# A change to a kernel

A Trainium2 kernel in raw Bass. Each change is traced through the code before it is run; then its result is given, and at the end why.

## The inputs

From the reference program:

~~~python
kernel_name = 'mk_seq_preln_d4_jaxref_r8_e7dad8'
~~~

The reference program's inputs, by name, type and shape:

~~~text
L0_attn_x: float32 [1, 2048, 128]
L0_attn_decay_logit: float32 [128]
L0_attn_W: float32 [128, 128]
L0_attn_b: float32 [128]
L0_attn_conv_w: float32 [128, 1, 5]
L0_attn_conv_b: float32 [128]
L0_ffn_gate_w: float32 [16, 128]
L0_ffn_w1: float32 [16, 128, 64]
L0_ffn_w3: float32 [16, 128, 64]
L0_ffn_w2: float32 [16, 64, 128]
L1_attn_W_qkv: float32 [128, 384]
L1_attn_ln_gamma: float32 [8]
L1_attn_ln_beta: float32 [8]
L1_attn_W_proj: float32 [128, 128]
L1_attn_b_proj: float32 [128]
L1_ffn_gate_w: float32 [16, 128]
L1_ffn_w_gate: float32 [16, 128, 64]
L1_ffn_w_up: float32 [16, 128, 64]
L1_ffn_w_down: float32 [16, 64, 128]
L1_ffn_ws_gate: float32 [128, 64]
L1_ffn_ws_up: float32 [128, 64]
L1_ffn_ws_down: float32 [64, 128]
L2_attn_W_qkva: float32 [384, 128]
L2_attn_gamma: float32 [128]
L2_ffn_Wg: float32 [128, 8]
L2_ffn_bg: float32 [8]
L2_ffn_W1: float32 [8, 128, 256]
L2_ffn_b1: float32 [8, 256]
L2_ffn_W2: float32 [8, 256, 128]
L2_ffn_b2: float32 [8, 128]
L3_attn_proj_mat: float32 [8, 128]
L3_attn_wq: float32 [128, 128]
L3_attn_bq: float32 [128]
L3_attn_wk: float32 [128, 128]
L3_attn_bk: float32 [128]
L3_attn_wv: float32 [128, 128]
L3_attn_bv: float32 [128]
L3_attn_wo: float32 [128, 128]
L3_attn_bo: float32 [128]
L3_attn_ln1_g: float32 [128]
L3_attn_ln1_b: float32 [128]
L3_attn_w1: float32 [128, 512]
L3_attn_b1: float32 [512]
L3_attn_w2: float32 [512, 128]
L3_attn_b2: float32 [128]
L3_attn_ln2_g: float32 [128]
L3_attn_ln2_b: float32 [128]
L3_ffn_W1: float32 [128, 512]
L3_ffn_b1: float32 [512]
L3_ffn_W2: float32 [512, 128]
L3_ffn_b2: float32 [128]
~~~

## The kernel

This version passes the check below. Parts that the changes do not touch are left out, as marked.

~~~python
from contextlib import ExitStack
import numpy as np
import concourse.bass as bass
from concourse import mybir
F32 = mybir.dt.float32
F32R = mybir.dt.float32r
U32 = mybir.dt.uint32
ALU = mybir.AluOpType
ACT = mybir.ActivationFunctionType
AX = mybir.AxisListType
P = 128
T = 2048
CH = 512
NC = T // CH
TL = CH // P
NH, HD = 16, 8
WIN = 64
TAPS = 5
# ... lines 19 to 22 left out
SPLIT = [
# ... lines 24 to 39 left out
MADE = [("wt0s", 128), ("taps", TAPS * 128), ("wqk1c", 256)]
# ... lines 41 to 46 left out
SPLIT_AT, _end = places([s_ for s_ in SPLIT if s_[0] in (
# ... lines 48 to 55 left out
SPLIT_AT = SPLIT_AT | _region_a | _over_a | _region_b | _over_b
# ... lines 57 to 79 left out
PIECES = pieces()
# ... lines 81 to 87 left out
FFN0 = Ffn("ffn0", 1, 1, 16, 8, "w1_0", "w3_0", "w2_0", ACT.Silu, 4, 8)
FFN1 = Ffn("ffn1", 3, 3, 16, 9, "wg1", "wu1", "wd1", ACT.Silu, 2, 8, 1, 8)
FFN2 = Ffn("ffn2", 5, 5, 8, 16, "w1_2", None, "w2_2", ACT.Relu, 2, 8, 2)
# ... lines 91 to 99 left out
    _f.dense = not _f.experts
    _f.lag = 2 if _f.dense else 3
ROUTED = {f.norm: f for f in FFNS if f.experts}
def build(nc, x_in, w_split, w_exact, w_raw, out):
    with ExitStack() as ctx:
# ... lines 105 to 108 left out
        def sem(name):
            return ctx.enter_context(nc.semaphore(name))
        X = sb("X", [P, NC * TL, P])
        Z = sb("Z", [P, NC * TL, P])
        PAD = TAPS // 2
        XH = sb("XH", [P, T + 2 * PAD], F32R)
        XL = sb("XL", [P, T + 2 * PAD], F32R)
        WH = sb("WH", [P, NSPLIT], F32R)
        WL = sb("WL", [P, NSPLIT], F32R)
# ... lines 118 to 124 left out
        S0 = sb("S0", [P, T])
        B = sb("B", [P, 12, CH])
        buf = [B[:, i, :] for i in range(12)]
        rbuf = [sb(f"rbuf{i}", [P, CH], F32R) for i in range(4)]
        VB = sb("VB", [P, TL, NH // 2, 2, 2, HD + 1])
        KVT = sb("KVT", [P, 2, 4, P])
        WM = sb("WM", [P, 4, P], F32R)
        small = sb("small", [P, 1024])
        IDX = sb("IDX", [P, TL, 8], U32)
        VEC = sb("VEC", [P, 32])
        GG, UU = (ctx.enter_context(nc.psum_tensor(name, [P, 2 * CH], F32)) for name in ("gate_banks", "up_banks"))
        G = [GG[:, 0:CH], GG[:, CH:2 * CH]]
        U = [UU[:, 0:CH], UU[:, CH:2 * CH]]
# ... lines 138 to 161 left out
        EQ = cut(TL * NH * 4)
# ... lines 163 to 165 left out
        wmean = cut(32)
        mhalf = VEC[:, 0:1]
        a_dec, one_minus_a, bias0 = VEC[:, 1:2], VEC[:, 2:3], VEC[:, 3:4]
# ... lines 169 to 172 left out
        zero = VEC[:, 16:17]
        def raw(name, a=0, n=None):
            o, w = RAW_AT[name]
            return WR[:, o + a:o + a + (w - a if n is None else n)]
        ident = raw("ident")
        x_loaded = [sem(f"x_loaded{c}") for c in range(NC)]
        raw_loaded = sem("raw_loaded")
        piece_loaded = [sem(f"piece_loaded{k}") for k in range(STAGES)]
        piece_ready = sem("piece_ready")
# ... lines 182 to 187 stand in the diff
        act_chain = sem("act_chain")
        pool_chain = sem("pool_chain")
        stats_ready = sem("stats_ready")
        rstd_ready = sem("rstd_ready")
        xn_ready = sem("xn_ready")
        norm_turned = sem("norm_turned")
        x32_ready = sem("x32_ready")
        xh_ready = sem("xh_ready")
# ... lines 196 to 207 left out
        y_full = sem("y_full")
# ... lines 209 to 220 left out
        s_high = sem("s_high")
        s_low = sem("s_low")
# ... lines 223 to 247 left out
        phase_weights = sem("phase_weights")
# ... lines 249 to 274 left out
        def chunk(ap2, c, pad=0):
            return ap2[:, bass.ds(c * CH + pad, CH)]
        def tiles(a3, c):
            return a3[:, bass.ds(c * TL, TL), :]
        def bcast(ap, shape):
            return ap.broadcast_to(shape)
# ... lines 281 to 288 left out
        def front_dve(v, chain, n, c, pos):
# ... lines 290 to 305 left out
            if pos == 1:
                v.wait_ge(rstd_ready, sbase + 1)
# ... lines 308 to 316 left out
                else:
                    i.then_inc(xn_ready, 1)
            if pos == 11 and n == 6:
                v.wait_ge(rstd_ready, sbase + 2)
# ... lines 321 to 323 left out
                i.then_inc(xn_ready, 1)
            if pos == 3:
                v.wait_ge(x32_ready, m + 1)
                nc.vector.tensor_copy(chunk(XH, c, PAD), X32[:, :]).then_inc(xh_ready, 1)
                v.wait_ge(xh_ready, m + 1)
                nc.vector.tensor_tensor(chunk(XL, c, PAD), X32[:, :], chunk(XH, c, PAD).bitcast(F32),
                                        ALU.subtract).then_inc(xl_ready, 1)
# ... lines 331 to 343 left out
            if pos == 5 and n != 3:
                v.wait_ge(logits_tok, r + 1)
                chain(nc.vector.tensor_reduce(rmax[:, :], Rv, AX.X, ALU.max))
                nc.vector.tensor_tensor(re, Rv, bcast(rmax[:, :].unsqueeze(2), [P, TL, E]),
                                        ALU.subtract).then_inc(shifted, 1)
# ... lines 349 to 357 left out
            if pos == 8:
# ... lines 359 to 364 left out
                nc.vector.tensor_reduce(RM[:, 0:TL * E], EQ[:, 0:TL * E * K].rearrange(
                    "p (a k) -> p a k", k=K), AX.X, ALU.add).then_inc(chosen, 1)
# ... lines 367 to 387 left out
        def front_pool(g, chain, n, c, pos):
            m = count(n, c)
            sbase = m + max(0, m - count(6, 0)) if n <= 6 else m + NC
            if pos == 0 or pos == 1 and n == 6:
                g.wait_ge(stats_ready, sbase + pos + 1)
                chain(nc.gpsimd.tensor_scalar(ve[:, :], mv[:, :, 1], 1.0, EPS, ALU.mult, ALU.add))
                i = nc.gpsimd.tensor_tensor(rs[:, :], ve[:, :], bcast(mhalf, [P, TL]), ALU.pow)
                if n == 4:
                    chain(i)
                    chain(nc.gpsimd.tensor_tensor(ss[:, :], rs[:, :], rs[:, :], ALU.mult))
                    chain(nc.gpsimd.tensor_tensor(ss[:, :], ss[:, :], mv[:, :, 1], ALU.mult))
                    chain(nc.gpsimd.tensor_scalar(ss[:, :], ss[:, :], float(P), 1e-24, ALU.mult, ALU.max))
                    chain(nc.gpsimd.tensor_tensor(rr[:, :], ss[:, :], bcast(mhalf, [P, TL]), ALU.pow))
                    i = nc.gpsimd.tensor_tensor(rs[:, :], rs[:, :], rr[:, :], ALU.mult)
                i.then_inc(rstd_ready, 1)
        def front_act(a, chain, n, c, pos):
            m = count(n, c)
            if pos == 2:
# ... lines 406 to 408 left out
                if n == 4:
                    nc.scalar.activation(X32[:, :], TN[:, :], ACT.Copy, scale=gam2).then_inc(x32_ready, 1)
                elif n in (6, 7):
                    g_, b_ = ("g1_3", "e1_3") if n == 6 else ("g2_3", "e2_3")
                    nc.scalar.activation(X32[:, :], TN[:, :], ACT.Identity, scale=raw(g_), bias=raw(b_))\
                        .then_inc(x32_ready, 1)
                else:
                    nc.scalar.activation(X32[:, :], TN[:, :], ACT.Copy).then_inc(x32_ready, 1)
# ... lines 417 to 421 left out
            if pos == 4:
                a.wait_ge(logits_t, r + 1)
                bias = raw("bg2") if n == 5 else zero
                nc.scalar.activation(YL[:, :], R[:, :], ACT.Identity, bias=bias).then_inc(logits_sb, 1)
            if pos == 6:
                Rv = R[:, 0:TL * E].rearrange("p (t e) -> p t e", t=TL)
                re = RE[:, 0:TL * E].rearrange("p (t e) -> p t e", t=TL)
                if n == 3:
                    a.wait_ge(logits_tok, r + 1)
                    nc.scalar.activation(re, Rv, ACT.Sigmoid).then_inc(scored, 1)
# ... lines 432 to 434 left out
            if pos == 10:
                a.wait_ge(weights_t, r + 1)
                nc.scalar.activation(SCT[:, bass.ds(c % 2 * CH, CH)], R[:, :], ACT.Copy)\
                    .then_inc(weights_sb, 1)
        YL = sb("YL", [P, CH])
        mv0 = EQ[:, 0:2 * NC * TL].rearrange("p (a b) -> p a b", b=2)
        ve0, rs0 = EQ[:, 32:48], EQ[:, 48:64]
# ... lines 442 to 447 stand in the diff
                i = nc.vector.bn_stats(stats0[:, c * TL + j, :], X[:, c * TL + j, :])
            chain(i)
            for j in range(TL):
                i = nc.vector.bn_aggr(mv0[:, c * TL + j, :], stats0[:, c * TL + j, :])
            i.then_inc(stats_ready, 1)
        def first_rstd(g, chain, c):
# ... lines 454 to 460 stand in the diff
                i = nc.vector.tensor_scalar(Z[:, j, :], X[:, j, :], mv0[:, j, 0:1], rs0[:, j:j + 1],
                                            ALU.subtract, ALU.mult)
            i.then_inc(xn_ready, 1)
        def first_turn(pe, c):
            pe.wait_ge(xn_ready, c + 1)
            for j in range(TL):
# ... lines 467 to 483 stand in the diff
            m = count(n, c)
            if pos == 2:
                pe.wait_ge(xn_ready, m + 1)
                if m:
                    pe.wait_ge(x32_ready, m)
                if turned["tails"]:
                    pe.wait_ge(res_done, turned["tails"])
                turned["norms"] += 1
                for j in range(TL):
                    i = nc.tensor.transpose(TN[:, j * P:(j + 1) * P], XN[:, j, :], ident)
                i.then_inc(norm_turned, 1)
            f = ROUTED.get(n)
# ... lines 496 to 499 left out
            if pos == 4:
# ... lines 501 to 506 left out
                mm3(R[:, :], wh(f"gate{(n - 1) // 2}"), (chunk(XH, c, PAD), chunk(XL, c, PAD)), True, True)\
                    .then_inc(logits_t, 1)
            if pos == 5:
                pe.wait_ge(logits_sb, r + 1)
                for j in range(TL):
                    i = nc.tensor.matmul(R[:, j * E:(j + 1) * E], YL[:, j * P:(j + 1) * P], ident[:, 0:E],
                                         start=True, stop=True)
                i.then_inc(logits_tok, 1)
            if pos == 10:
                pe.wait_ge(weights_tok, r + 1)
                for j in range(TL):
                    i = nc.tensor.transpose(R[:, j * P:(j + 1) * P], SC2[:, j, :], ident)
# ... lines 519 to 523 left out
        def tail_pe(pe, t, c):
            n = count(t, c)
            pe.wait_ge(yt_ready, n + 1)
            if turned["norms"]:
                pe.wait_ge(x32_ready, turned["norms"])
# ... lines 529 to 531 left out
            for j in range(TL):
                i = nc.tensor.transpose(TN[:, j * P:(j + 1) * P], YT[:, j * P:(j + 1) * P], ident)
            i.then_inc(yt_turned, 1)
        def tail_dve(v, chain, t, c):
# ... lines 536 to 538 left out
            if t == 6:
                nc.vector.tensor_tensor(tiles(Z, c), tiles(Z, c), Yv, ALU.add).then_inc(res_done, 1)
            elif t == 7:
                chain(nc.vector.tensor_tensor(tiles(Z, c), tiles(Z, c), Yv, ALU.add))
                nc.vector.tensor_tensor(tiles(X, c), tiles(X, c), tiles(Z, c), ALU.add).then_inc(res_done, 1)
            else:
                nc.vector.tensor_tensor(tiles(X, c), tiles(X, c), Yv, ALU.add).then_inc(res_done, 1)
# ... lines 546 to 553 left out
        AO = [buf[0], buf[1]]
        MO = [buf[2], buf[3]]
        HO = [buf[4], buf[5], buf[6]]
# ... lines 557 to 567 left out
        STEPS_AT = {
            4: {0: (2, 3), 1: (0,), 3: (1, 11)},
            8: {0: (0, 4), 1: (1, 5), 2: (11, 2), 3: (6, 3, 7), 4: (8,), 6: (9,), 7: (10,)},
            9: {0: (0, 4), 1: (5,), 2: (1,), 3: (6,), 5: (7, 11, 2, 8), 6: (9,), 7: (3, 10)},
            16: {0: (0,), 1: (4,), 2: (1,), 3: (5,), 4: (11,), 5: (6,), 7: (2, 7), 8: (3,), 9: (8,), 11: (9,), 13: (10,)},
        }
# ... lines 574 to 584 stand in the diff
            if b == (min(f.lag + tail_late, f.blocks - 1) if c else tail_late):
                hook(-1)
            if c == NC - 1:
                hook(EARLY + b)
        def ffn_pe(pe, f, c, hook):
            if c == 0:
# ... lines 591 to 599 left out
            def up(c, b):
                n = block_no(f, c, b)
                xs = (chunk(XH, c, PAD), chunk(XL, c, PAD))
# ... lines 603 to 609 left out
            def spread(c, b):
                if f.dense or b == f.plain_block or b % f.spread_every:
# ... lines 612 to 618 left out
                nc.tensor.matmul(SP[:, :], WE[:, o:o + P], SCT[:, bass.ds(c % 2 * CH, CH)],
                                 start=True, stop=True).then_inc(spread_full, 1)
            def down(c, b):
                n = block_no(f, c, b)
                if b == 0:
                    y_bank_free(pe, f.tail, c)
                    if f.experts == 8:
                        s = SCT[:, bass.ds(c % 2 * CH, CH)]
# ... lines 627 to 630 left out
                mm3(Y[:, :], wh(f.down, b * P), (rbuf[n % 2][:, :], rbuf[2 + n % 2][:, :]),
                    b == 0 and f.experts != 8, b == f.blocks - 1).then_inc(down_done, 1)
            for b in range(f.blocks):
                up(c, b)
                if late_start(f, c, b):
# ... lines 636 to 641 left out
        def ffn_act(a, chain, f, c, hook):
            if c == 0:
                body_start(a, f.tail, 0)
            def act(c, b):
                n = block_no(f, c, b)
                a.wait_ge(first_full, n + 1)
                if in_stage(f, c, b, 2):
                    a.wait_ge(hl_ready if f.dense else mul_done if f.gate else h_ready, n - 1)
                if f.gate:
                    nc.scalar.activation(AO[n % 2], G[n % 2][:, :], ACT.Silu).then_inc(act_done, 1)
                else:
                    bias = {"ffn2": "b1_2", "ffn3": "b1_3", "ffn4": "fb1"}[f.key]
                    nc.scalar.activation(AO[n % 2], G[n % 2][:, :], ACT.Relu, bias=raw(bias, b, 1))\
                        .then_inc(act_done, 1)
            def high(c, b):
# ... lines 657 to 660 left out
                nc.scalar.activation(rbuf[n % 2][:, :], HO[n % 3], ACT.Copy).then_inc(hh_ready, 1)
            def result(c):
                yt_free(a, f.tail, c)
                a.wait_ge(down_done, block_no(f, c, f.blocks - 1) + 1)
                bias = {"ffn3": raw("b2_3"), "ffn4": raw("fb2")}.get(f.key, zero)
                nc.scalar.activation(YT[:, :], Y[:, :], ACT.Identity, bias=bias).then_inc(yt_ready, 1)
            for b in range(f.blocks):
                act(c, b)
                if late_start(f, c, b):
                    hook(LATE_ROUTE)
                if not f.dense:
                    for at_ in lagged(f, c, b, 2 if f.gate else 1):
                        high(*at_)
# ... lines 674 to 678 left out
        def ffn_dve(v, chain, f, c, hook):
            if c == 0:
                body_start(v, f.tail, 0)
            def gate(c, b):
# ... lines 683 to 687 left out
                nc.vector.tensor_tensor(MO[n % 2], AO[n % 2], U[n % 2][:, :], ALU.mult).then_inc(mul_done, 1)
            def weigh(c, b):
# ... lines 690 to 696 left out
                else:
                    v.wait_ge(spread_full, f.spread0 + f.spread * c + b // f.spread_every + 1)
                    nc.vector.tensor_tensor(HO[n % 3], src, SP[:, :], ALU.mult).then_inc(h_ready, 1)
            def split(c, b):
                n = block_no(f, c, b)
                v.wait_ge(act_done, n + 1)
                if in_stage(f, c, b, 2):
                    v.wait_ge(down_done, n - 1)
                nc.vector.tensor_copy(rbuf[n % 2][:, :], AO[n % 2]).then_inc(hh_ready, 1)
# ... lines 706 to 711 stand in the diff
                        weigh(*at_)
                elif f.dense:
                    split(c, b)
                else:
                    weigh(c, b)
                if not f.dense and (c, b) == (NC - 1, f.blocks - 1):
# ... lines 718 to 720 left out
        def low(e_, eng, f, n):
            eng.wait_ge(hh_ready, n + 1)
            if e_ is nc.vector and n:
                eng.wait_ge(hl_ready, n)
            e_.tensor_tensor(rbuf[2 + n % 2][:, :], AO[n % 2] if f.dense else HO[n % 3],
                             rbuf[n % 2][:, :].bitcast(F32), ALU.subtract).then_inc(hl_ready, 1)
# ... lines 727 to 732 stand in the diff
                        low(nc.gpsimd, g, f, block_no(f, *at_))
                hooks(f, c, b, hook, 0)
                if b % 3 == 2:
                    work()
# ... lines 737 to 765 stand in the diff
        GR = 2 * NH
        QN = [S0[:, 0:CH], S0[:, CH:2 * CH]]
        KN = [S0[:, 2 * CH:3 * CH], S0[:, 3 * CH:4 * CH]]
        Zf = Z[:, :, :].rearrange("p a b -> p (a b)")
        AT = [Zf[:, 0:CH], Zf[:, CH:2 * CH]]
        qc, kc = Zf[:, 2 * CH:3 * CH], Zf[:, 3 * CH:4 * CH]
        KM = [B[:, 4 * k_:4 * k_ + 4, :].rearrange("p a b -> p (a b)").rearrange("p (h t) -> p h t", h=NH)
              for k_ in range(2)]
        PRB = [buf[8], buf[9]]
        PT = [buf[10], buf[11]]
        WK = sb("WK", [P, 3, CH])
# ... lines 777 to 783 left out
        def attn_early_pe(pe, b):
            if b == 0:
                pe.wait_ge(made_ready, 2)
# ... lines 787 to 802 left out
        def attn_prepare_pe(pe, c, step):
            xs = (chunk(XH, c, PAD), chunk(XL, c, PAD))
            if step == 0:
# ... lines 806 to 808 left out
                else:
                    pe.wait_ge(weights_sb, FFN0.router0 + NC)
                mm3(VQ(c)[:, :], wh("wqk1c", 0), xs, True, True).then_inc(qkv_full, 1)
            if step == 1:
# ... lines 813 to 815 left out
                mm3(R[:, :], wh("wqk1c", P), xs, True, True).then_inc(qkv_full, 1)
            if step == 2:
                pe.wait_ge(centred, 2 * c + 2)
                nc.tensor.matmul(R[0:GR, :], raw("mean_k"), sqk, start=True, stop=False)
                nc.tensor.matmul(R[0:GR, :], raw("mean_q"), sqq, start=False, stop=True).then_inc(var_full, 1)
# ... lines 821 to 826 left out
            if step == 4:
# ... lines 828 to 830 left out
                nc.tensor.matmul(R[:, :], raw("spread_k")[0:GR, :], rstd, start=True, stop=True).then_inc(rstd_full, 1)
            if step == (4 if c else 5):
# ... lines 833 to 836 left out
                nc.tensor.matmul(VQ(c)[:, :], raw("spread_q")[0:GR, :], rstd, start=True, stop=True).then_inc(rstd_full, 1)
        def attn_values_pe(pe, c, half):
# ... lines 839 to 843 left out
            for w in range(4):
                i = nc.tensor.transpose(R[:, w * P:(w + 1) * P],
                                        VTD[:, 4 * half + w, :, :].rearrange("p s t -> p (s t)"), ident)
            i.then_inc(v_turned, 1)
        def attn_prepare_act(a, c, step):
            if step in (0, 1):
# ... lines 850 to 854 left out
                nc.scalar.activation(dst, src[:, :], ACT.Copy).then_inc(centred, 1)
            if step == 2:
                a.wait_ge(var_full, c + 1)
                nc.scalar.activation(sdev, R[0:GR, :], ACT.Sqrt, bias=epsv[0:GR, :]).then_inc(var_read, 1)
            if step == 3:
                a.wait_ge(qkv_full, 3 * c + 3)
                if c:
                    a.wait_ge(v_turned, 2 * c)
                for s_ in range(2):
                    i = nc.scalar.activation(VTD[:, :, s_, :], VQ(c)[:, :].rearrange("p (w t) -> p w t", t=WIN), ACT.Copy)
# ... lines 865 to 870 stand in the diff
            for s_ in range(2):
                rows = slice(64 * s_, 64 * s_ + 64)
                for i_ in range(2):
                    for w in range(2):
                        i = nc.scalar.activation(VB[rows, 2 * half + i_, :, w, s_, 0:HD],
                                                 src[rows, i_, w, :, s_, :], ACT.Copy)
            i.then_inc(v_placed, 1)
        def attn_prepare_dve(v, c, step):
# ... lines 879 to 881 left out
            if step == 4:
                for k, (bank_, x, dst) in enumerate(((R, kc, KN), (VQ(c), qc, QN))):
                    v.wait_ge(rstd_full, 2 * c + k + 1)
                    v.wait_ge(centred, 2 * c + 2)
                    nc.vector.tensor_tensor(x, x, bank_[:, :], ALU.mult).then_inc(qk_read, 1)
# ... lines 887 to 889 left out
                    nc.vector.tensor_scalar(dst[c % 2], x, raw("ln_g1"), raw("ln_b1"), ALU.mult, ALU.add)\
                        .then_inc(qk_ready, 1)
        def attn_mask(eng, tile):
# ... lines 893 to 898 left out
            if tile >= 2:
                eng.wait_ge(s_full, 2 * (tile - 2) + (1 if eng is nc.vector else 2))
            for h in heads:
                dst, src = KM[tile % 2][:, h, :], KN[c % 2][:, i_ * P:(i_ + 1) * P]
                if eng is nc.scalar:
                    i = eng.activation(dst, src, ACT.Copy, scale=raw("head_mask", h, 1))
                else:
                    i = eng.tensor_scalar(dst, src, raw("head_mask", h, 1), None, ALU.mult)
# ... lines 907 to 991 left out
        def attn_project_pe(pe, c):
            pe.wait_ge(piece_ready, READY_AT["wproj"])
            pe.wait_ge(al_ready, c + 1)
            mm3(Y[:, :], wh("wproj"), (rbuf[0][:, :], rbuf[1][:, :]), True, True).then_inc(y_full, 1)
        def attn_out_act(a, c):
# ... lines 997 to 999 left out
            nc.scalar.activation(A32w, Y[:, :], ACT.Copy).then_inc(a32_ready, 1)
        def attn_project_act(a, c):
            yt_free(a, 2, c)
            a.wait_ge(y_full, count_y(2, c) + 1)
            nc.scalar.activation(YT[:, :], Y[:, :], ACT.Identity, bias=raw("bproj")).then_inc(yt_ready, 1)
        def attn_project_dve(v, c):
            v.wait_ge(a32_ready, c + 1)
            if c:
                v.wait_ge(y_full, count_y(2, c))
            nc.vector.tensor_copy(rbuf[0][:, :], A32w).then_inc(ah_ready, 1)
# ... lines 1010 to 1012 left out
        def attn_act(a, chain, c, hook):
# ... lines 1014 to 1017 left out
            def evac(N):
# ... lines 1019 to 1021 left out
                nc.scalar.activation(PT[N % 2], U[N % 2][:, :], ACT.Copy).then_inc(pt_ready, 1)
# ... lines 1023 to 1122 left out
        def scan_act(a, chain, c, hook):
            scan_start(a, c)
            a.wait_ge(scan_in, 3 * c + 1)
            nc.scalar.activation(buf[c % 2], SB[c % 2][0][:, :], ACT.Sigmoid).then_inc(sig_ready, 1)
        def scan_dve(v, chain, c, hook):
# ... lines 1128 to 1135 left out
            nc.vector.tensor_tensor(YT[:, :], buf[2], SB[c % 2][2][:, :], ALU.mult).then_inc(yt_ready, 1)
# ... lines 1137 to 1159 left out
        def lin_proj_pe(pe, cp, s_):
# ... lines 1161 to 1167 left out
            else:
                pe.wait_ge(weights_sb, FFN2.router0 + NC)
# ... lines 1170 to 1183 left out
        def lin_turn_act(a, cp):
# ... lines 1185 to 1188 left out
            nc.scalar.activation(V4[:, cp % 2, :], PB(cp)[:, :], ACT.Copy).then_inc(v4_ready, 1)
        def lin_proj_act(a, cp, s_):
            k = proj_no(cp, s_)
            a.wait_ge(proj_full, k + 1)
            if s_ == VSTEP:
                if cp >= 1:
                    a.wait_ge(vt_turned, cp)
                nc.scalar.activation(VT3[:, :], PB(cp)[:, :], ACT.Identity, bias=raw("bv")).then_inc(proj_sb, 1)
# ... lines 1197 to 1199 left out
            nc.scalar.activation(P32[s_ % 2], PB(cp)[:, :], ACT.Identity,
                                 bias=raw("bk4" if cp < NC else "bq4", s_, 1)).then_inc(proj_sb, 1)
        def lin_split(e_, g, cp, s_):
# ... lines 1203 to 1208 left out
            if cp:
                nc.gpsimd.tensor_scalar(dst, P32[s_ % 2], 1.0, 0.0, ALU.mult, ALU.add).then_inc(ks_high, 1)
# ... lines 1211 to 1269 left out
        def lin_round_act(a, p):
# ... lines 1271 to 1275 left out
            nc.scalar.activation(RB[p % 4], TB[p % 2][:, :], ACT.Identity, bias=roundv).then_inc(m_ready, 1)
        def lin_round_dve(v, p):
# ... lines 1278 to 1280 left out
            nc.vector.tensor_scalar(RB[p % 4], TB[p % 2][:, :], ROUND, None, ALU.add).then_inc(m_ready_dve, 1)
        def lin_rest(v, p):
# ... lines 1283 to 1286 left out
            nc.vector.scalar_tensor_tensor(RB[p % 4], RB[p % 4], ROUND, TB[p % 2][:, :],
                                           ALU.subtract, ALU.subtract).then_inc(r_ready, 1)
# ... lines 1289 to 1292 left out
        def lin_trig(a, p):
            a.wait_ge(ab_ready, p + 1)
            nc.scalar.activation(CS[p % 4], AB[p % 4], ACT.Sin, scale=-TURN, bias=half_pi).then_inc(cos_ready, 1)
            nc.scalar.activation(SN[p % 4], RB[p % 4], ACT.Sin, scale=-TURN).then_inc(sin_ready, 1)
# ... lines 1297 to 1328 left out
        def lin_pe(pe, cp, hook):
            if cp == 0:
                body_start(pe, 6, 0)
                pe.wait_ge(phase_weights, 1)
                for p in range(2):
                    lin_phases(pe, p)
            for n in range(UP):
# ... lines 1336 to 1339 left out
                if cp == NC and n == 0:
                    pe.wait_ge(kvf_ready, 1)
                    pe.wait_ge(proj_sb, proj_no(NC, 4))
                    pe.wait_ge(x32_ready, turned["norms"])
# ... lines 1344 to 1384 left out
        def lin_dve(v, chain, cp, hook):
# ... lines 1386 to 1388 left out
            for n in range(UP):
# ... lines 1390 to 1396 left out
                if cp == NC and n == 1:
                    v.wait_ge(kv_turned, 1)
                    v.wait_ge(kvt_cleared, 1)
                    for s_ in range(2):
                        for j in range(4):
                            at_ = lambda ap2: ap2.rearrange("p (g k d) -> p g k d", g=4, d=HD)[:, :, j, :]
                            i = nc.vector.tensor_copy(at_(KVT[:, s_, j, :]), at_(TURNED[s_][:, j * P:(j + 1) * P]))
# ... lines 1404 to 1407 left out
        def output_act(a, c):
# ... lines 1409 to 1413 left out
            nc.scalar.activation(A32[:, :], OB[c % 2][:, :], ACT.Copy).then_inc(oq_read, 1)
        def project_pe(pe, c):
            y_bank_free(pe, 6, c)
            pe.wait_ge(al_ready, NC + c + 1)
            mm3(Y[:, :], wh("wo3"), (rbuf[0][:, :], rbuf[1][:, :]), True, True).then_inc(y_full, 1)
        def project_act(a, c):
            yt_free(a, 6, c)
            a.wait_ge(y_full, count_y(6, c) + 1)
            nc.scalar.activation(YT[:, :], Y[:, :], ACT.Identity, bias=raw("bo")).then_inc(yt_ready, 1)
        def project_dve(v, c):
            v.wait_ge(oq_read, c + 1)
            if c:
                v.wait_ge(y_full, count_y(6, c))
            nc.vector.tensor_copy(rbuf[0][:, :], A32[:, :]).then_inc(ah_ready, 1)
            v.wait_ge(ah_ready, NC + c + 1)
            nc.vector.tensor_tensor(rbuf[1][:, :], A32[:, :], rbuf[0][:, :].bitcast(F32), ALU.subtract)\
                .then_inc(al_ready, 1)
        roundv = VEC[:, 17:18]
        STAGES_ = [
            ("stage0", 0, 0), (FFN0, 1, 1), ("attn", 2, 2), (FFN1, 3, 3), ("scan", 4, 4), (FFN2, 5, 5),
            ("keys", None, 6), ("queries", 6, None), (FFN3, 7, 7), (FFN4, 8, 8),
        ]
        def slots():
            bodies = [(body, t, n, c) for body, t, n in STAGES_ for c in range(NC)]
            fronts = [(n, c) if n else None for _, _, n, c in bodies] + [None, None]
            tails = []
            for k, (body, t, n, c) in enumerate(bodies):
                tail = tails.pop() if tails else None
                if t is not None:
                    tails.append((t, c))
                yield body, c, tail, fronts[k + 2], fronts[k + 1]
        BODY = {
            "stage0": (stage0_pe, stage0_act, stage0_dve), "attn": (attn_pe, attn_act, attn_dve),
            "scan": (scan_pe, scan_act, scan_dve),
            "keys": (lin_pe, lin_act, lin_dve),
            "queries": tuple((lambda *args, f_=f_: f_(*args[:-2], NC + args[-2], args[-1]))
                             for f_ in (lin_pe, lin_act, lin_dve)),
        }
        HOOKED = ("attn", "keys", "queries")
# ... lines 1453 to 1459 stand in the diff
                        if tail:
                            do_tail(*tail)
                    elif pos >= EARLY:
                        if body in (FFN0, FFN2):
                            early = (attn_early_pe, attn_early_act, attn_early_dve) if body is FFN0 else \
                                (lin_early_pe, lin_early_act, lin_early_dve)
                            early[which](eng, pos - EARLY)
                    elif pos == LATE_NORM:
                        do_front(body.norm, 1, 2)
                        do_front(body.norm, 1, 3)
                    elif pos == LATE_ROUTE:
                        do_front(body.norm, 0, 10)
                    else:
                        front = late_norm if pos in (2, 3) else norm if pos in NORM_STEPS else route
                        if front:
                            do_front(*front, pos)
                if isinstance(body, Ffn):
                    (ffn_pe, ffn_act, ffn_dve)[which](*([eng] + ([chain] if which else []) + [body, c, hook]))
                else:
                    first = () if body != "scan" else (3, 0) if which == 2 else (2,)
                    for pos in first:
                        hook(pos)
                    args = [c, hook]
# ... lines 1483 to 1492 stand in the diff
        @block.sync
        def _(sp):
            for c in range(NC):
                sp.dma_start(tiles(X, c), x_in[bass.ts(c, CH), :].rearrange("(t p) d -> p t d", p=P))\
                    .then_inc(x_loaded[c], 16)
                if c == 0:
# ... lines 1499 to 1504 left out
            for c in range(NC):
                sp.wait_ge(res_done, count(8, c) + 1)
                sp.dma_start(out[bass.ts(c, CH), :].rearrange("(t p) d -> p t d", p=P), tiles(X, c))\
# ... lines 1508 to 1510 left out
        def _(g):
            chain = Chain(g, pool_chain)
            state = [0]
            def work(limit):
# ... lines 1515 to 1518 left out
                _, kind, _, at_, _, n = PIECES[i]
# ... lines 1520 to 1525 left out
                if kind == "exact":
                    nc.gpsimd.tensor_scalar(WE[:, at_:at_ + n], s_, 1.0, 0.0, ALU.mult, ALU.add)\
                        .then_inc(piece_ready, 1)
                else:
                    hi = WH[:, at_:at_ + n]
                    chain(nc.gpsimd.tensor_scalar(hi, s_, 1.0, 0.0, ALU.mult, ALU.add))
                    nc.gpsimd.tensor_tensor(WL[:, at_:at_ + n], s_, hi.bitcast(F32), ALU.subtract)\
                        .then_inc(piece_ready, 1)
            nc.gpsimd.memset(SC2[:, :, :].rearrange("p t k -> p (t k)"), 0.0).then_inc(scores_cleared, 1)
            g.wait_ge(fills_ready, 1)
# ... lines 1536 to 1539 left out
            for body, c, tail, norm, route in slots():
                def hook(pos):
                    if pos in NORM_STEPS and norm:
                        front_pool(g, chain, *norm, pos)
                limit = {"stage0": 0, FFN0: 1, "attn": 2, FFN1: 2, "scan": 3, FFN2: 3}.get(body, 3)
                if isinstance(body, Ffn):
                    ffn_pool(g, chain, body, c, hook, lambda: work(limit))
                elif body in ("keys", "queries"):
                    lin_pool(g, c + (NC if body == "queries" else 0), hook)
                elif body == "attn":
# ... lines 1550 to 1552 left out
                        hook(pos)
                        work(limit)
                if c == NC - 1:
                    while state[0] < len(PIECES) and PIECES[state[0]][0] <= limit:
                        work(limit)
        @block.scalar
        def _(a):
# ... lines 1560 to 1567 stand in the diff
        def _(v):
# ... lines 1569 to 1631 stand in the diff
def kernel(**inputs):
    import concourse.bacc as _bacc
    from concourse.bass_utils import run_bass_kernel_spmd as _run
    f = {k: np.asarray(v) for k, v in inputs.items()}
    def rows(a):
        a = a.reshape(a.shape[0], -1)
        return np.concatenate([a, np.zeros((P - a.shape[0], a.shape[1]), a.dtype)]) if a.shape[0] < P else a
    def wide(a):
        return np.concatenate([a, np.zeros((a.shape[0], P - a.shape[1]), a.dtype)], axis=1)
# ... lines 1641 to 1644 left out
    def cols(a):
        return a.reshape(-1, P).T
    def four_times(a):
        return np.tile(a.reshape(-1, 4, 1, P // 4), (1, 1, 4, 1)).reshape(-1, 4 * P)
    qkv = f["L1_attn_W_qkv"]
    z64 = np.zeros((P, 64), np.float32)
    w = {
        "gate0": wide(f["L0_ffn_gate_w"].T), "w1_0": experts(f["L0_ffn_w1"]), "w3_0": experts(f["L0_ffn_w3"]),
        "w2_0": blocks(f["L0_ffn_w2"].reshape(-1, P)),
        "wqk1": qkv[:, 0:2 * P], "wv1": qkv[:, 2 * P:], "wproj": f["L1_attn_W_proj"],
        "gate1": wide(f["L1_ffn_gate_w"].T),
        "wg1": np.concatenate([experts(f["L1_ffn_w_gate"]), f["L1_ffn_ws_gate"], z64], axis=1),
        "wu1": np.concatenate([experts(f["L1_ffn_w_up"]), f["L1_ffn_ws_up"], z64], axis=1),
        "wd1": blocks(np.concatenate([f["L1_ffn_w_down"].reshape(-1, P), f["L1_ffn_ws_down"], z64.T], axis=0)),
        "wqkva": f["L2_attn_W_qkva"].T, "gate2": wide(f["L2_ffn_Wg"]), "w1_2": experts(f["L2_ffn_W1"]),
        "w2_2": blocks(f["L2_ffn_W2"].reshape(-1, P)),
        "b2_2": rows(np.tile(np.stack([f["L2_ffn_b2"], np.zeros_like(f["L2_ffn_b2"])], axis=1).reshape(NH, P), (2, 1))),
        "wq3": four_times(f["L3_attn_wq"]), "wk3": four_times(f["L3_attn_wk"]), "wv3": f["L3_attn_wv"], "wo3": f["L3_attn_wo"],
        "w1_3": f["L3_attn_w1"], "w2_3": blocks(f["L3_attn_w2"]), "fw1": f["L3_ffn_W1"], "fw2": blocks(f["L3_ffn_W2"]),
        "wt0": f["L0_attn_W"].T, "proj": np.tile(f["L3_attn_proj_mat"], (NH, 1)),
        "decay": cols(f["L0_attn_decay_logit"]), "convw": f["L0_attn_conv_w"].reshape(P, TAPS),
        "b0": cols(f["L0_attn_b"]), "convb": cols(f["L0_attn_conv_b"]),
        "ln_g1": cols(np.tile(f["L1_attn_ln_gamma"], NH)), "ln_b1": cols(np.tile(f["L1_attn_ln_beta"], NH)),
        "bproj": cols(f["L1_attn_b_proj"]), "gamma2": cols(f["L2_attn_gamma"]),
        "bg2": rows(f["L2_ffn_bg"].reshape(-1, 1)), "b1_2": cols(f["L2_ffn_b1"].reshape(-1)),
        "bq4": four_times(f["L3_attn_bq"].reshape(1, P)).reshape(4, P).T,
        "bk4": four_times(f["L3_attn_bk"].reshape(1, P)).reshape(4, P).T, "bv": cols(f["L3_attn_bv"]),
# ... lines 1672 to 1675 left out
    k = np.arange(P)
    w["ident"] = np.eye(P, dtype=np.float32)
    for at_, name in ((0, "q"), (NH, "k")):
        w["mean_" + name] = (k[:, None] // HD + at_ == k[None, :2 * NH]).astype(np.float32) / HD
        w["spread_" + name] = rows((k[:2 * NH, None] == k[None, :] // HD + at_).astype(np.float32))
    w["iota"] = np.tile(np.arange(16, dtype=np.float32), (P, 1))
# ... lines 1682 to 1688 left out
        return np.ascontiguousarray(np.concatenate([w[n] for n in names], axis=1))
# ... lines 1690 to 1703 left out
~~~

## The check

Each version is built for the chip and then run in the instruction-level simulator with its race detector on. The run must end, and the outputs must be finite and agree with the reference within bounds. A version can fail by a data race, a semaphore race, a deadlock, NaN or inf, wrong values, a read of memory that it has not written, or a refusal by the build. The simulator fills memory that was never written with NaN and refuses most reads of bytes that still belong to an earlier tile. The race detector takes semaphore waits and drains, with what follows from them, as order. Queue order serves between TensorE's matmuls and transposes, except in the row-tile case below; on another engine it does not order a compute instruction's write after an earlier compute instruction's read, whatever the distance. It also counts as data races, when nothing orders them, two engines on one PSUM bank and 32-partition quadrant, reads included; two matmuls from different row tiles of one tiling mode into one bank and quadrant; and two Pool instructions in which different Q7 cores both read or both write the same 16 partitions, the cores being counted from each operand's start partition. A wait on an engine's compute instruction covers its earlier compute instructions. Most reads of SBUF or PSUM bytes last written under another tensor's name are refused, padding included.

## Change 1, to the kernel above

~~~diff
--- before.py
+++ after.py
@@ -182,6 +182,10 @@
         consts_ready = sem("consts_ready")
         decay_ready = sem("decay_ready")
         made_ready = sem("made_ready")
+        made_high = sem("made_high")
+        phases_high = sem("phases_high")
+        values_cleared = sem("values_cleared")
+        ema_ready = sem("ema_ready")
         fills_ready = sem("fills_ready")
         out_stored = sem("out_stored")
         dve_chain = sem("dve_chain")
@@ -442,6 +446,9 @@
         stats0 = EQ[:, 64:64 + 6 * NC * TL].rearrange("p (a b) -> p a b", b=6)
         TN0 = [TN, G[0], G[1], U[0]]
         XF0 = [buf[4 + c] for c in range(NC)]
+        nm0, nb0 = EQ[:, 160:176], EQ[:, 176:192]
+        MADE = B[:, 0:2, :].rearrange("p a b -> p (a b)")
+        NORM_ON_ACT = 2
         def first_stats(v, chain, c):
             v.wait_ge(x_loaded[c], 16)
             for j in range(TL):
@@ -454,7 +461,13 @@
             g.wait_ge(stats_ready, c + 1)
             w = slice(c * TL, c * TL + TL)
             chain(nc.gpsimd.tensor_scalar(ve0[:, w], mv0[:, w, 1], 1.0, EPS, ALU.mult, ALU.add))
-            nc.gpsimd.tensor_tensor(rs0[:, w], ve0[:, w], bcast(mhalf, [P, TL]), ALU.pow).then_inc(rstd_ready, 1)
+            if c >= NORM_ON_ACT:
+                nc.gpsimd.tensor_scalar(nm0[:, w], mv0[:, w, 0], -1.0, 0.0, ALU.mult, ALU.add)
+            i = nc.gpsimd.tensor_tensor(rs0[:, w], ve0[:, w], bcast(mhalf, [P, TL]), ALU.pow)
+            if c >= NORM_ON_ACT:
+                chain(i)
+                i = nc.gpsimd.tensor_tensor(nb0[:, w], nm0[:, w], rs0[:, w], ALU.mult)
+            i.then_inc(rstd_ready, 1)
         def first_normalise(v, c):
             v.wait_ge(rstd_ready, c + 1)
             for j in range(c * TL, c * TL + TL):
@@ -467,17 +480,74 @@
                 i = nc.tensor.transpose(TN0[c][:, j * P:(j + 1) * P], Z[:, c * TL + j, :], ident)
             i.then_inc(norm_turned, 1)
             turned["norms"] += 1
+        def first_normalise_act(a, c):
+            a.wait_ge(rstd_ready, c + 1)
+            for j in range(c * TL, c * TL + TL):
+                i = nc.scalar.activation(Z[:, j, :], X[:, j, :], ACT.Identity, scale=rs0[:, j:j + 1],
+                                         bias=nb0[:, j:j + 1])
+            i.then_inc(xn_ready, 1)
         def first_copy(a, c):
             a.wait_ge(norm_turned, c + 1)
             nc.scalar.activation(XF0[c], TN0[c][:, :], ACT.Copy).then_inc(x32_ready, 1)
-        def first_split(v, chain, c):
+            nc.scalar.activation(chunk(XH, c, PAD), TN0[c][:, :], ACT.Copy).then_inc(xh_ready, 1)
+        def first_scan(v, c):
             v.wait_ge(x32_ready, c + 1)
-            nc.vector.tensor_copy(chunk(XH, c, PAD), XF0[c]).then_inc(xh_ready, 1)
-            chain(nc.vector.tensor_tensor_scan(S0[:, c * CH:(c + 1) * CH], bcast(a_dec, [P, CH]), XF0[c],
-                                               0.0 if c == 0 else S0[:, c * CH - 1:c * CH], ALU.mult, ALU.add))
+            if c:
+                v.wait_ge(ema_ready, c)
+            nc.vector.tensor_tensor_scan(S0[:, c * CH:(c + 1) * CH], bcast(a_dec, [P, CH]), XF0[c],
+                                         0.0 if c == 0 else S0[:, c * CH - 1:c * CH], ALU.mult, ALU.add).then_inc(ema_ready, 1)
+        def first_low(v, c):
             v.wait_ge(xh_ready, c + 1)
             nc.vector.tensor_tensor(chunk(XL, c, PAD), XF0[c], chunk(XH, c, PAD).bitcast(F32),
                                     ALU.subtract).then_inc(xl_ready, 1)
+        def state_high(a, c):
+            a.wait_ge(ema_ready, c + 1)
+            if c >= 2:
+                a.wait_ge(y_full, c - 1)
+            nc.scalar.activation(rbuf[c % 2][:, :], chunk(S0, c), ACT.Copy).then_inc(s_high, 1)
+        def state_low(v, c):
+            e = c % 2
+            v.wait_ge(s_high, c + 1)
+            nc.vector.tensor_tensor(rbuf[2 + e][:, :], chunk(S0, c), rbuf[e][:, :].bitcast(F32), ALU.subtract)\
+                .then_inc(s_low, 1)
+        def taps_act(a, chain):
+            for k in range(TAPS):
+                nc.scalar.activation(MADE[:, P * (1 + k):P * (2 + k)], ident, ACT.Copy, scale=raw("convw", k, 1))
+            chain(nc.scalar.activation(MADE[:, 0:P], raw("wt0"), ACT.Copy, scale=one_minus_a))
+            o = SPLIT_AT["wt0s"][0]
+            nc.scalar.activation(WH[:, o:o + 6 * P], MADE[:, 0:6 * P], ACT.Copy).then_inc(made_high, 1)
+        def taps_low(v):
+            o = SPLIT_AT["wt0s"][0]
+            v.wait_ge(made_high, 1)
+            nc.vector.tensor_tensor(WL[:, o:o + 6 * P], MADE[:, 0:6 * P], WH[:, o:o + 6 * P].bitcast(F32),
+                                    ALU.subtract).then_inc(made_ready, 1)
+        def centre_weights(v, chain):
+            w3 = raw("wqk1").rearrange("p (g d) -> p g d", d=HD)
+            made = buf[8][:, 0:2 * P]
+            chain(nc.vector.tensor_reduce(wmean[:, :], w3, AX.X, ALU.add))
+            chain(nc.vector.tensor_scalar(wmean[:, :], wmean[:, :], 1.0 / HD, None, ALU.mult))
+            chain(nc.vector.tensor_tensor(made.rearrange("p (g d) -> p g d", d=HD), w3,
+                                          bcast(wmean[:, :].unsqueeze(2), [P, 32, HD]), ALU.subtract))
+            o = SPLIT_AT["wqk1c"][0]
+            chain(nc.vector.tensor_copy(WH[:, o:o + 2 * P], made))
+            nc.vector.tensor_tensor(WL[:, o:o + 2 * P], made, WH[:, o:o + 2 * P].bitcast(F32),
+                                    ALU.subtract).then_inc(made_ready, 1)
+        def later_weights(g, chain):
+            WM32 = buf[11]
+            for j in range(4):
+                i = nc.gpsimd.tensor_scalar(WM32[:, j * P:(j + 1) * P], raw("proj"), raw("head_of_4", j, 1),
+                                            1.0 / (float(np.sqrt(HD)) * 2.0 * float(np.pi)), ALU.mult, ALU.mult)
+            chain(i)
+            wm = WM[:, :, :].rearrange("p j m -> p (j m)")
+            chain(nc.gpsimd.tensor_scalar(wm, WM32, 1.0, 0.0, ALU.mult, ALU.add))
+            for r_ in (32, 96):
+                i = nc.gpsimd.tensor_tensor(wm[r_:r_ + 32, :], WM32[r_:r_ + 32, :], wm[r_:r_ + 32, :].bitcast(F32),
+                                            ALU.subtract)
+            i.then_inc(phase_weights, 1)
+            chain(nc.gpsimd.memset(VB[:, :, :, :, :, :].rearrange("p i q w h d -> p (i q w h d)"), 0.0))
+            for s_ in range(2):
+                i = nc.gpsimd.memset(VB[64 * s_:64 * s_ + 64, :, :, :, s_, HD].rearrange("p i q w -> p (i q) w"), 1.0)
+            i.then_inc(values_cleared, 1)
         def shift_count(n, c):
             return {1: 0, 5: NC}[n] + c
         def front_pe(pe, n, c, pos):
@@ -574,11 +644,12 @@
         EARLY = 20
         ALL_STEPS = (0, 1, 11, 2, 3, 4, 5, 6, 7, 8, 9, 10)
         NORM_STEPS = (0, 1, 11, 2, 3)
+        STAGE0_STEPS = (0, 4, 5, 1, 6, 7, 8, 2, 9, 3, 10)
         LATE_NORM, LATE_ROUTE = 12, 13
         def late_start(f, c, b):
             return f in (FFN0, FFN2) and (c, b) == (0, 0)
         def hooks(f, c, b, hook, tail_late):
-            if late_start(f, c, b):
+            if late_start(f, c, b) and f is FFN2:
                 hook(LATE_NORM)
             for pos in STEPS_AT[f.blocks].get(b, ()):
                 hook(pos)
@@ -706,6 +777,8 @@
                 if not low_on_pool(f, c, b):
                     low(nc.vector, v, f, n)
             for b in range(f.blocks):
+                if f is FFN0 and (c, b) == (0, 1):
+                    centre_weights(v, chain)
                 if f.gate:
                     gate(c, b)
                     for at_ in lagged(f, c, b, 1):
@@ -727,6 +800,8 @@
         def low_on_pool(f, c, b):
             return c * f.blocks + b < NC * f.blocks - 2
         def ffn_pool(g, chain, f, c, hook, work):
+            if f is FFN0 and c == 0:
+                later_weights(g, chain)
             for b in range(f.blocks):
                 for at_ in lagged(f, c, b, 0 if f.dense else 2):
                     if low_on_pool(f, *at_):
@@ -737,29 +812,29 @@
         def stage0_pe(pe, c, hook):
             if c == 0:
                 pe.wait_ge(made_ready, 1)
-                pe.wait_ge(x32_ready, NC)
             pe.wait_ge(xl_ready, min(c + 2, NC))
             bank_, e = (Y, SP)[c % 2][:, :], c % 2
             if c >= 2:
                 pe.wait_ge(yt_ready, c - 1)
             for k in range(TAPS):
+                if c == NC - 1 and k == 3:
+                    hook(4)
                 mm3(bank_, wh("taps", k * P), (chunk(XH, c, k), chunk(XL, c, k)), k == 0, False)
             pe.wait_ge(s_low, c + 1)
             mm3(bank_, wh("wt0s"), (rbuf[e][:, :], rbuf[2 + e][:, :]), False, True).then_inc(y_full, 1)
+            if c == 0:
+                first_turn(pe, NC - 1)
         def stage0_act(a, chain, c, hook):
+            if c == NC - 1:
+                hook(4)
             yt_free(a, 0, c)
             a.wait_ge(y_full, c + 1)
             nc.scalar.activation(YT[:, :], (Y, SP)[c % 2][:, :], ACT.Identity, bias=bias0).then_inc(yt_ready, 1)
+            if c + 2 < NC:
+                state_high(a, c + 2)
         def stage0_dve(v, chain, c, hook):
-            e = c % 2
-            if hook and c < 2:
-                return
             if c >= 2:
-                v.wait_ge(y_full, c - 1)
-            nc.vector.tensor_copy(rbuf[e][:, :], chunk(S0, c)).then_inc(s_high, 1)
-            v.wait_ge(s_high, c + 1)
-            nc.vector.tensor_tensor(rbuf[2 + e][:, :], chunk(S0, c), rbuf[e][:, :].bitcast(F32), ALU.subtract)\
-                .then_inc(s_low, 1)
+                state_low(v, c)
         UN = 2 * TL
         NU = NC * UN
         HU = NH // 2
@@ -865,6 +940,7 @@
                 i.then_inc(v_copied, 1)
         def attn_values_act(a, c, half):
             a.wait_ge(v_turned, 2 * c + half + 1)
+            a.wait_ge(values_cleared, 1)
             if c:
                 a.wait_ge(o_full, UN * (c - 1) + 4 * half + 4)
             src = R[:, :].rearrange("p (i w q h d) -> p i w q h d", i=2, w=2, q=HU, h=2)
@@ -1453,7 +1529,7 @@
         def walk(which, eng, chain, do_front, do_tail):
             late = False
             for body, c, tail, norm, route in slots():
-                was_late, late = late, body in ("stage0", "scan") or isinstance(body, Ffn) and body.dense
+                was_late, late = late, body == "scan" or isinstance(body, Ffn) and body.dense
                 late_norm = norm if not late else route if was_late else None
                 def hook(pos):
                     if pos == -1:
@@ -1483,10 +1559,10 @@
                     BODY[body][which](*([eng] + ([chain] if which == 2 or which == 1 and body not in ("keys", "queries") else []) + args))
                     if body not in HOOKED:
                         if body == "stage0":
-                            first = (0,)
+                            first = (0, 4) if c == NC - 1 else (0,)
                             hook(0)
                         hook(-1)
-                        for pos in ALL_STEPS:
+                        for pos in STAGE0_STEPS if body == "stage0" else ALL_STEPS:
                             if pos not in first and (c, pos) != (NC - 1, 10):
                                 hook(pos)
         block = ctx.enter_context(nc.Block())
@@ -1560,8 +1636,16 @@
             chain = Chain(a, act_chain)
             a.wait_ge(raw_loaded, 16)
             nc.scalar.activation(a_dec, raw("decay"), ACT.Sigmoid).then_inc(decay_ready, 1)
-            for c in range(NC):
-                first_copy(a, c)
+            chain(nc.scalar.activation(one_minus_a, raw("decay"), ACT.Sigmoid, scale=-1.0))
+            taps_act(a, chain)
+            first_copy(a, 0)
+            first_normalise_act(a, 2)
+            first_copy(a, 1)
+            first_copy(a, 2)
+            state_high(a, 0)
+            first_normalise_act(a, 3)
+            state_high(a, 1)
+            first_copy(a, 3)
             a.wait_ge(consts_ready, 1)
             walk(1, a, chain, lambda n, c, pos: front_act(a, chain, n, c, pos), lambda t, c: None)
         @block.vector
@@ -1569,63 +1653,38 @@
             chain = Chain(v, dve_chain)
             for ap, value in ((mhalf, -0.5), (half_pi, float(np.pi / 2)), (epsv, EPS), (roundv, ROUND)):
                 nc.vector.memset(ap, value)
-            WM32 = buf[11]
-            nc.vector.memset(zero, 0.0).then_inc(fills_ready, 1)
-            for c in range(NC):
-                first_stats(v, chain, c)
-            for c in range(NC):
-                first_normalise(v, c)
             for t_ in (XH, XL):
                 nc.vector.memset(t_[:, 0:PAD].bitcast(F32), 0.0)
-                chain(nc.vector.memset(t_[:, T + PAD:T + 2 * PAD].bitcast(F32), 0.0))
+                nc.vector.memset(t_[:, T + PAD:T + 2 * PAD].bitcast(F32), 0.0)
+            nc.vector.memset(zero, 0.0).then_inc(fills_ready, 1)
+            first_stats(v, chain, 0)
+            first_normalise(v, 0)
+            first_stats(v, chain, 1)
+            first_stats(v, chain, 2)
+            first_normalise(v, 1)
             v.wait_ge(raw_loaded, 16)
-            v.wait_ge(decay_ready, 1)
-            for c in range(2):
-                first_split(v, chain, c)
             nc.vector.tensor_scalar(gam2, raw("gamma2"), float(np.sqrt(P)), None, ALU.mult)
             nc.vector.tensor_tensor(bias0, raw("b0"), raw("convb"), ALU.add).then_inc(consts_ready, 1)
-            made = B[:, 0:2, :].rearrange("p a b -> p (a b)")
-            for k in range(TAPS):
-                nc.vector.tensor_scalar(made[:, P * (1 + k):P * (2 + k)], ident, raw("convw", k, 1), None, ALU.mult)
-            chain(nc.vector.tensor_scalar(one_minus_a, a_dec, -1.0, 1.0, ALU.mult, ALU.add))
-            chain(nc.vector.tensor_scalar(made[:, 0:P], raw("wt0"), one_minus_a, None, ALU.mult))
-            def split_made(at_, n):
-                o = SPLIT_AT["wt0s"][0] + at_
-                chain(nc.vector.tensor_copy(WH[:, o:o + n], made[:, at_:at_ + n]))
-                nc.vector.tensor_tensor(WL[:, o:o + n], made[:, at_:at_ + n], WH[:, o:o + n].bitcast(F32),
-                                        ALU.subtract).then_inc(made_ready, 1)
-            split_made(0, 6 * P)
-            for c in range(2, NC):
-                first_split(v, chain, c)
-            stage0_dve(v, chain, 0, None)
-            stage0_dve(v, chain, 1, None)
-            w3 = raw("wqk1").rearrange("p (g d) -> p g d", d=HD)
-            chain(nc.vector.tensor_reduce(wmean[:, :], w3, AX.X, ALU.add))
-            chain(nc.vector.tensor_scalar(wmean[:, :], wmean[:, :], 1.0 / HD, None, ALU.mult))
-            chain(nc.vector.tensor_tensor(made[:, P * 6:P * 8].rearrange("p (g d) -> p g d", d=HD), w3,
-                                          bcast(wmean[:, :].unsqueeze(2), [P, 32, HD]), ALU.subtract))
-            split_made(6 * P, 2 * P)
-            for j in range(4):
-                mask = raw("head_of_4", j, 1)
-                i = nc.vector.tensor_scalar(WM32[:, j * P:(j + 1) * P], raw("proj"), mask,
-                                            1.0 / (float(np.sqrt(HD)) * 2.0 * float(np.pi)), ALU.mult, ALU.mult)
-            chain(i)
-            wm = WM[:, :, :].rearrange("p j m -> p (j m)")
-            chain(nc.vector.tensor_copy(wm, WM32))
-            for r_ in (32, 96):
-                i = nc.vector.tensor_tensor(wm[r_:r_ + 32, :], WM32[r_:r_ + 32, :], wm[r_:r_ + 32, :].bitcast(F32),
-                                            ALU.subtract)
-            i.then_inc(phase_weights, 1)
-            chain(nc.vector.memset(VB[:, :, :, :, :, :].rearrange("p i q w h d -> p (i q w h d)"), 0.0))
-            for s_ in range(2):
-                nc.vector.memset(VB[64 * s_:64 * s_ + 64, :, :, :, s_, HD].rearrange("p i q w -> p (i q) w"), 1.0)
+            taps_low(v)
+            first_low(v, 0)
+            first_low(v, 1)
+            v.wait_ge(decay_ready, 1)
+            first_scan(v, 0)
+            first_stats(v, chain, 3)
+            first_low(v, 2)
+            state_low(v, 0)
+            first_scan(v, 1)
+            first_scan(v, 2)
+            state_low(v, 1)
+            first_low(v, 3)
+            first_scan(v, 3)
             walk(2, v, chain, lambda n, c, pos: front_dve(v, chain, n, c, pos),
                  lambda t, c: tail_dve(v, chain, t, c))
             tail_dve(v, chain, 8, NC - 1)
         @block.tensor
         def _(pe):
             pe.wait_ge(raw_loaded, 16)
-            for c in range(NC):
+            for c in range(NC - 1):
                 first_turn(pe, c)
             walk(0, pe, None, lambda n, c, pos: front_pe(pe, n, c, pos), lambda t, c: tail_pe(pe, t, c))
             tail_pe(pe, 8, NC - 1)
~~~

### Trace

1. Hunks in order.
- New semaphores: `made_high`, `phases_high`, `values_cleared`, `ema_ready`.
- `nm0` and `nb0` take EQ columns 160:192. A local `MADE` covers buf[0:2]. `NORM_ON_ACT = 2`.
- `first_rstd` also forms -mean and -mean*rstd for chunks 2 and 3.
- `first_normalise_act` writes Z on ScalarE and increments `xn_ready`. `first_copy` also writes XH.
- The old split becomes `first_scan` and `first_low`. New: `state_high`, `state_low`, `taps_act`, `taps_low`, `centre_weights` (buf[8]), and `later_weights` on Pool (buf[11], WM, VB).
- `STAGE0_STEPS` is new, and `LATE_NORM` is limited to FFN2.
- `centre_weights` runs at FFN0 block (0,1), and `later_weights` at FFN0 start.
- `stage0_*` are reworked, with `first_turn(pe, 3)` after chunk 0.
- `attn_values_act` waits for `values_cleared`. `walk` lateness changes.
- The ScalarE, VectorE and TensorE preambles are reordered.

2. EQ space. `cut(TL * NH * 4)` gives 4*16*4 = 256 columns. mv0 is 0:32, ve0 32:48, rs0 48:64, stats0 64:160, nm0 160:176, nb0 176:192. They are disjoint and inside the tile.

3. `first_rstd`, c=2: `chain` on ve0, then nm0, then pow into rs0, then `chain(i)`, then nb0 = nm0*rs0. The wait on the pow covers the earlier nm0 write. The result is rs*x - mean*rs, the same value as before up to rounding. nb0 carries the `rstd_ready` increment and is the last instruction, so ScalarE's wait covers both pointer operands. The values are sound.

4. Who increments `xn_ready` now? In `first_normalise` it is VectorE, for chunks 0 and 1. In `first_normalise_act` it is ScalarE, for chunks 2 and 3. The waiter is `pe.wait_ge(xn_ready, c + 1)` in `first_turn`, which counts 1, 2, 3, 4 and takes the count to name the chunk. So the increments must occur in the order 0, 1, 2, 3.

5. The VectorE preamble runs `first_stats 0`, `first_normalise 0`, `first_stats 1`, `first_stats 2`, `first_normalise 1`. The stats of chunk 2 therefore precede the normalise of chunk 1.
- ScalarE runs `taps_act`, `first_copy(a, 0)`, then `first_normalise_act(a, 2)`.
- Its waits on TensorE and Pool before the chunk 2 increment are `norm_turned` >= 1 and `rstd_ready` >= 3.
- `norm_turned` 1 comes from `first_turn(pe, 0)`, which needs `xn_ready` 1, the chunk 0 normalise.
- `rstd_ready` 3 comes from Pool after `stats_ready` 3, which is the last instruction of `first_stats(v, chain, 2)`.

6. Is VectorE's chunk 1 increment ordered before ScalarE's chunk 2 increment? The chain reaches VectorE only as far as `first_stats 2`. `first_normalise 1` is issued after that and waits only for `rstd_ready` 2. Pool's step for chunk 3 does not wait for it, and nothing ScalarE has waited for by then depends on it. The later links, from `first_copy(a, 1)` on, stand after the increment in question. The two increments are unordered.

7. Values by hand: after chunk 0, `xn_ready` = 1. PE stands in `first_turn(pe, 1)` at `wait_ge(xn_ready, 2)`. In one order VectorE makes 2 and Z tiles 4..7 are written. In the other, ScalarE makes 2 with Z tiles 8..11 written, while PE reads `Z[:, 4..7, :]`, possibly mid-write. Two different increments can meet the wait. ScalarE's longer preamble makes the good order likely in time, but time is no ordering. This is a fault of the semaphore kind, with a data race on Z behind it.

8. The other ends of that semaphore: chunk 3's increment waits for `rstd_ready` 4, from `first_stats 3`, which stands after `first_normalise 1`. ScalarE's own chunk 2 increment is earlier on its queue, and `first_copy(a, 1)` and `first_copy(a, 2)` stand between. Wait 4 is unambiguous, and so is wait 3: it needs three of the first three increments, chunk 3 being behind `norm_turned` 3. Only wait 2 is open.

9. Deadlock check of the preamble.
- PE turns 0, 1, 2, then stage0 chunk 0 needs `made_ready` 1, `xl_ready` 2 and `s_low` 1.
- `taps_low` waits for `made_high`, raised before any ScalarE wait on PE. `first_low` 0 and 1 need `xh_ready` 1 and 2, from `first_copy` 0 and 1.
- `first_low 2` needs copy 2. `state_low 0` needs `s_high` 1, from `state_high(a, 0)` after `ema_ready` 1, which `first_scan 0` already gave.
- `state_high 1` needs `ema_ready` 2, from scan 1. `first_copy(a, 3)` needs turn 3, after stage0 chunk 0. VectorE then does `first_low 3`. No cycle.

10. Scan: `first_scan` waits for `ema_ready` c before reading the previous chunk's last column. That read-after-write is covered. The four scan increments all come from VectorE in order.

11. Taps: the Copy scaling writes MADE columns 0:768. `chain` on the last covers the rest, then WH is written. `taps_low` waits for `made_high`. FFN0's AO writes to buf[0] stand behind `first_full`, hence behind PE's `made_ready` wait. The local name MADE would break an earlier use inside `build`, and none is printed.

12. `later_weights` on Pool reads raw data. Pool's front wait on `stats_ready` in stage0 chunks 2 and 3 follows VectorE's `raw_loaded` wait, so the bytes are ordered. The VB readers and writers gain `values_cleared` through `attn_values_act`. WM readers wait for `phase_weights`. The users of buf[8] and buf[11] in left-out lines cannot be settled.

13. Pads of XH and XL: the VectorE memsets precede its `xl_ready` increments, and PE waits for those. ScalarE writes from column PAD on, disjoint bytes. Closed.

14. Weighing: build and progress look sound, and no certain value fault appears. The `xn_ready` count of 2, reachable by either VectorE's chunk 1 or ScalarE's chunk 2, has no closing line and arises early. The forecast is that the detector reports a semaphore race at `first_turn(pe, 1)`; a report as a data race on Z is the nearest alternative.

Verdict before the run: it fails with a semaphore race (chance of passing: 9 in 100).

### Result

The version failed with a semaphore race.

~~~text
SemaphoreRace: Activation (I-1085) increments semaphore 124:xn_ready from 2 to 3 and is not ordered after PE (I-6283)'s wait for it >= 2, which can be met by DVE (I-3130) (incremented it to 2) and also by this update: on hardware the wait may pass after either.
~~~

## Trying a fix

Step 6 found it: `xn_ready` 2 to 3 is ScalarE's chunk 2; VectorE's chunk 1 made 2. ScalarE must wait for `xn_ready` at `c` first, keeping the new order. Separately, `later_weights` leaves Pool writes with shifted start partitions unordered before full-width ones; two waits order them.

~~~diff
--- before.py
+++ after.py
@@ -482,4 +482,5 @@
             turned["norms"] += 1
         def first_normalise_act(a, c):
+            a.wait_ge(xn_ready, c)
             a.wait_ge(rstd_ready, c + 1)
             for j in range(c * TL, c * TL + TL):
@@ -545,8 +546,10 @@
                                             ALU.subtract)
             i.then_inc(phase_weights, 1)
+            g.wait_ge(phase_weights, 1)
             chain(nc.gpsimd.memset(VB[:, :, :, :, :, :].rearrange("p i q w h d -> p (i q w h d)"), 0.0))
             for s_ in range(2):
                 i = nc.gpsimd.memset(VB[64 * s_:64 * s_ + 64, :, :, :, s_, HD].rearrange("p i q w -> p (i q) w"), 1.0)
             i.then_inc(values_cleared, 1)
+            g.wait_ge(values_cleared, 1)
         def shift_count(n, c):
             return {1: 0, 5: NC}[n] + c
~~~

The increment to 3 now follows both increments that the wait for 2 counts, so it needs no order against the wait itself. `first_normalise(v, 1)` depends on no ScalarE work, so no cycle arises. The Pool waits follow their own increments and cannot block. Counts and space stay unchanged. The remaining risk is a hidden fault in left-out users of buf[8], buf[11] or the reordered routing steps, which the early stop would have concealed. Chance of passing: 77 in 100.

The patched version passed the check.

The run confirms the three waits together; the patched version was not run on a chip. The `xn_ready` wait cures the fault: PE can meet >= 2 only after VectorE's chunk 1. It gives up the overlap of ScalarE's chunk 2 normalise with that chunk; at chunk 3 it adds nothing. Moving `first_copy(a, 1)` ahead of `first_normalise_act(a, 2)` would instead order the increment after PE's wait (not run). The two Pool waits were not tested alone, so no run shows their need. They rest on the check's rule that different Q7 cores must not write the same 16 partitions without order.

## Why change 1 failed

The rule that decides the case: a wait must not be satisfiable by either of two unordered updates. For a `>=` wait, an increment that the wait did not count is safe when it is ordered after the wait, or after the increments that the wait counted. ScalarE's had neither order.

A chip could be harmed. The Trainium skill's architecture page says engines run in parallel and synchronize only through semaphores. If ScalarE increments first, PE may transpose `Z` tiles 4 to 7 before VectorE has written them (not run). Before the change only VectorE's `first_normalise` fed these waits, in chunk order.

The trace in hindsight. The forecast was right. Steps 5 to 7 decided it.

Step 6 is false where it says "Pool's step for chunk 3 does not wait for it". That step waits for `stats_ready` >= 4, raised by `first_stats(v, chain, 3)` after `first_normalise(v, 1)`, as step 8 itself uses. The finding stands, since chunk 2's increment needs only 3.

The failing run settled wait 2 only. The patched version then passed, so no fault showed beyond what its three waits cover. Step 12 left `buf[8]` and `buf[11]` to left-out lines. It also never tested the Q7 cores of the `wm` operations starting at 32 and 96 or of the `VB` memsets, where the patched version adds waits; whether those places faulted without them is not run.

To carry over. When part of a loop's work moves to a second engine but keeps the same counting semaphore, check for each wait value whether the new engine's increment could arrive before the old engine's, following only what the new engine has waited for.
